# A change to a kernel

A Trainium2 kernel in raw Bass. Each change is traced through the code before it is run; then its result is given, and at the end why.

## The inputs

From the reference program:

~~~python
kernel_name = 'mk_conv_preact_d1_conv_nchw128_r2_94fca1'
~~~

The reference program's inputs, by name, type and shape:

~~~text
x: float32 [4, 64, 128, 128]
L0_conv_w_qkv: float32 [192, 64]
L0_conv_b_qkv: float32 [192]
L0_conv_w_dw: float32 [192, 1, 3, 3]
L0_conv_b_dw: float32 [192]
L0_conv_temperature: float32 [4, 1, 1]
L0_conv_w_mlp: float32 [64, 64]
L0_conv_b_mlp: float32 [64]
L0_conv_w_proj: float32 [64, 64]
L0_conv_b_proj: float32 [64]
~~~

## The kernel

This version passes the check below. Parts that the changes do not touch are left out, as marked.

~~~python
from contextlib import ExitStack
import numpy as np
import concourse.bass as bass
from concourse import mybir
ALU = mybir.AluOpType
ACT = mybir.ActivationFunctionType
F32 = mybir.dt.float32
AX_X = mybir.AxisListType.X
B, C, H, W = 4, 64, 128, 128
HEADS, WS = 4, 8
HW = WS * WS
QKV = 3 * C
P = 2 * C
PAIRS = B // 2
TAPS = 9
EPS = 1e-5
BAND = 2 * WS
BANDS = H // BAND
CHUNKS = PAIRS * BANDS
COLS = W // WS
HALF = C // 2
NW = 4 * COLS
BATCH = 4
BATCHES = COLS // BATCH
STEPS = CHUNKS * BATCHES
PATCH = WS + 2
NPATCH = PATCH * PATCH
EDGES = 9
K = NPATCH + EDGES
FIXED = NPATCH + 3
TOP = FIXED + 3
PIECE = 12
PIECES = QKV // PIECE
WIDE = 2 * BATCH
STAT_ROWS = 512 // W
STATS = H // STAT_ROWS
SPLIT = 16
GATES = 4
BLOCK = P // 4
LOOKS = (2, 2, 1, 1)
NEG = -3.0e38
TAP_ROWS = 32
PX = 2
TILES = P // TAP_ROWS
BUILDS = HW // (PX * TILES)
def band_of(n):
    return n if n < BANDS else CHUNKS - 1 - n
def rows_used(n):
    return TOP if band_of(n) == 0 else K if band_of(n) == BANDS - 1 else FIXED
def units():
    order = [("mean", 0), ("var", 0)]
    order += [("dw", 0, v) for v in range(3 * HALF // SPLIT)]
    for i in range(STEPS):
        fill = fillers(i)
        order += fill[:ahead(i)] + [("gate", j) for j in gates_in(i) if in_unit(j)] + fill[ahead(i):]
    return {name: at for at, name in enumerate(order)}
def fillers(i):
    n, a = i // BATCHES + 1, i % BATCHES
    if n == CHUNKS:
        return []
    if a < 2:
        fill = [("mix", n, g) for g in range(8 * a, 8 * a + 8)]
    else:
        fill = [("dw", n, v) for v in range(3 * (a - 2), 3 * (a - 2) + 3)]
    if (n, a) == (BANDS - 1, 0):
        fill += [("mean", 1)]
    if (n, a) == (BANDS - 1, 1):
        fill += [("var", 1)]
    return fill
def ahead(i):
    return 2 if i % BATCHES < 2 else 1
def gates_in(i):
    n, a = i // BATCHES + 1, i % BATCHES
    if a < 2:
        return (i + 2,)
    return (i + 1, i + 2) if a == 3 and n < CHUNKS else ()
def in_unit(j):
    return j > 1 and j % BATCHES == 1
def beside_scores(j):
    return j + 1 - max(j - 1, 0) // BATCHES
def gelus_in(i):
    a = i % BATCHES
    return (i, i + 1) if a == 2 else gates_in(i) if a == 3 else ()
def looks_until(i):
    return min(i // BATCHES * sum(LOOKS) + sum(LOOKS[:i % BATCHES]), STATS)
def build(nc, x, taps, hot, edges, weights, out):
    with ExitStack() as ctx:
        def sb(name, shape, dt=F32):
            return ctx.enter_context(nc.sbuf_tensor(name, shape, dt))
        def psum(name, shape):
            return ctx.enter_context(nc.psum_tensor(name, shape, F32))
        def sem(name):
            return ctx.enter_context(nc.semaphore(name))
# ... lines 94 to 97 left out
        T = sb("T", [P, BAND + 2, W + 2])
# ... lines 99 to 101 left out
        probs_t = sb("probs_t", [P, WIDE, C])
        v_t = sb("v_t", [P, BATCH * P])
# ... lines 104 to 115 left out
        at = [sum(sizes[:n]) for n in range(len(sizes) + 1)]
        ident, group_mean, mlp, proj_row, w1, other_head, b_mlp, b_proj = (
            consts[:, at[n]:at[n + 1]] for n in range(len(sizes)))
# ... lines 119 to 124 left out
        rest_ps = psum("rest_ps", [P, 4, 512])
        banks = [unit_ps, rest_ps]
        work = [unit_ps[:, 0:2], unit_ps[:, 2:4]]
        quarter = [half[:, 2 * m:2 * m + 2] for half in banks for m in range(2)]
        pair_ps = rest_ps[:, 0:2]
        turn_ps, proj_ps = pair_ps[:, :, 0:2 * P], pair_ps[:, :, 2 * P:]
        score_ps = rest_ps[:, 2:4]
# ... lines 132 to 145 left out
        full = [sem("full0"), sem("full1")]
        free = [sem("free0"), sem("free1")]
        first_full = [sem(f"first_full{m}") for m in range(4)]
        first_free = [sem(f"first_free{m}") for m in range(4)]
        half_ready = sem("half_ready")
        chain = sem("chain")
        built = sem("built")
        dw_ready = sem("dw_ready")
        first_copied = sem("first_copied")
        aggregated = sem("aggregated")
        centred = sem("centred")
        deviated = sem("deviated")
        seen_done = sem("seen_done")
        patches_ready = sem("patches_ready")
        gate_done = sem("gate_done")
        scores_done = sem("scores_done")
        v_t_done = sem("v_t_done")
        mix_done = sem("mix_done")
        proj_done = sem("proj_done")
        masked = sem("masked")
        max_ready = sem("max_ready")
        shifted = sem("shifted")
# ... lines 168 to 172 left out
        v_t_ready = sem("v_t_ready")
        gate_biased = sem("gate_biased")
        gate_ready = sem("gate_ready")
        table_loaded = sem("table_loaded")
        mixed_ready = sem("mixed_ready")
        by_row_in = [sem("by_row_in0"), sem("by_row_in1")]
        out_ready = sem("out_ready")
        number = units()
        halves = x.rearrange("(j b) c h w -> j (b c) h w", j=PAIRS)
        bands = out.rearrange("(j b) c h w -> j (b c) h w", j=PAIRS)
        def wait_full(engine, unit):
            engine.wait_ge(full[number[unit] % 2], number[unit] // 2 + 1)
        def wait_free(engine, unit):
            engine.wait_ge(free[number[unit] % 2], number[unit] // 2 + 1)
        def buffer(unit):
            return number[unit] % 2
        def projected(i):
            return proj_ps if i < STEPS - BATCHES else work[i % 2][:, :, 0:BATCH * HW]
        def band_rows(n):
            top = band_of(n) * BAND - 1
            return max(top, 0), min(top + BAND + 2, H), max(-top, 0)
        def evacuate_first(engine, copy, g):
            engine.wait_ge(first_full[g % 4], g // 4 + 1)
            copy(z[0:NPATCH, :, 4 * g:4 * g + 4].rearrange("p c (b t) -> p c b t", t=2),
                 quarter[g % 4][0:NPATCH, :, 0:2 * QKV].rearrange("p t (b c) -> p c b t", b=2)
                 ).then_inc(first_free[g % 4], 1)
        def evacuate_mix(engine, copy, n, g):
            unit = ("mix", n, g)
            wait_full(engine, unit)
            copy(z[0:NPATCH, :, 4 * g:4 * g + 4].rearrange("p c (b t) -> p c b t", t=2),
                 work[buffer(unit)][0:NPATCH, :, 0:2 * QKV].rearrange("p t (b c) -> p c b t", b=2)
                 ).then_inc(free[buffer(unit)], 1)
        def evacuate_dw(engine, copy, n, v):
            unit = ("dw", n, v)
            if n > 1:
                engine.wait_ge(v_t_done, (n - 1) * BATCHES)
            wait_full(engine, unit)
            kind, at = kind_of(v)
            copy(qkv[:, n % 2, kind, :, at:at + SPLIT],
                 work[buffer(unit)][:].rearrange("p a (c w) -> p w (a c)", w=NW)
                 ).then_inc(free[buffer(unit)], 1)
        def kind_of(v):
            return (2, 0, 1)[v // (HALF // SPLIT)], v % (HALF // SPLIT) * SPLIT
        block = ctx.enter_context(nc.Block())
        @block.sync
        def _(sp):
            def load_t(n):
                sp.wait_ge(patches_ready, n)
                lo, hi, to = band_rows(n)
                sp.dma_start(T[:, to:to + hi - lo, 1:1 + W], halves[n // BANDS, :, lo:hi, :]).then_inc(t_in, 16)
            def prefill(n):
                if n < 2:
                    sp.wait_ge(seen_done, 2 * BANDS)
                else:
                    sp.wait_ge(stored[n % 2], (n // 2) * 16)
                rows = slice(band_of(n) * BAND, (band_of(n) + 1) * BAND)
                sp.dma_start(staged[:, n % 2], halves[n // BANDS, :, rows, :]).then_inc(staged_in[n % 2], 16)
            def load_seen(i):
                for p in range(looks_until(i), looks_until(i + 1)):
                    if p >= 2:
                        sp.wait_ge(seen_done, 2 * BANDS + p - 1)
                    rows = slice(p * STAT_ROWS, (p + 1) * STAT_ROWS)
                    sp.dma_start(seen[:, p % 2], halves[1, :, rows, :]).then_inc(seen_in[p % 2], 16)
            def top_rows(which, p):
                wait_full(sp, ("dw", which * BANDS, 5))
                piece = slice(p * PIECE * NW, (p + 1) * PIECE * NW)
                sp.dma_start(z[FIXED:TOP].rearrange("p c w -> p (c w)")[:, piece],
                             edges[EDGES + 3 * which:EDGES + 3 * which + 3, piece]).then_inc(edges_in, 16)
            def to_rows(j):
                sp.wait_ge(mixed_ready, j + 1)
                if j > 1:
                    sp.wait_ge(proj_done, j - 1)
                for b in range(2):
                    for h in range(2):
                        for t in range(2):
                            here, there = 2 * (h ^ b) + t, 2 * b + h
                            sp.dma_start(by_row[there * BLOCK:(there + 1) * BLOCK, j % 2, t],
                                         gate[here * BLOCK:(here + 1) * BLOCK, j % GATES, b].rearrange(
                                             "p g y -> p (g y)")).then_inc(by_row_in[j % 2], 16)
            def store(n):
                sp.wait_ge(out_ready, (n + 1) * BATCHES)
                rows = slice(band_of(n) * BAND, (band_of(n) + 1) * BAND)
                sp.dma_start(bands[n // BANDS, :, rows, :], staged[:, n % 2]).then_inc(stored[n % 2], 16)
            for n in range(BANDS - 1):
                sp.dma_start(first[n], halves[0, :, n * BAND:(n + 1) * BAND, :]).then_inc(x_in[n], 16)
            sp.dma_start(first[-1][:, 0:BAND // 2], halves[0, :, H - BAND:H - BAND // 2, :]).then_inc(x_in[-1], 16)
            sp.dma_start(first[-1][:, BAND // 2:], halves[0, :, H - BAND // 2:, :]).then_inc(x_last, 16)
            sp.wait_ge(x_last, 16)
            sp.dma_start(z[NPATCH:K].rearrange("p c w -> p (c w)"), edges[0:EDGES]).then_inc(edges_in, 16)
            prefill(0)
            prefill(1)
            load_t(1)
            load_seen(0)
            for i in range(STEPS):
                n, a = i // BATCHES, i % BATCHES
                if i:
                    to_rows(i - 1)
                if a == 0 and n + 2 < CHUNKS:
                    load_t(n + 2)
                if a == 2 and n:
                    store(n - 1)
                if a == 3 and n and n + 1 < CHUNKS:
                    prefill(n + 1)
                load_seen(i + 1)
                if i == STEPS - BATCHES:
                    sp.wait_ge(seen_done, 2 * BANDS + STATS)
                    sp.dma_start(proj, weights[:, sum(sizes):]).then_inc(proj_in, 16)
                if a == 3 and 0 < n % BANDS < 5:
                    for p in range(4):
                        top_rows(n // BANDS, 4 * (n % BANDS - 1) + p)
            last = CHUNKS - 1
            for a in range(BATCHES):
                sp.wait_ge(out_ready, last * BATCHES + a + 1)
                columns = slice(a * BATCH * WS, (a + 1) * BATCH * WS)
                sp.dma_start(bands[PAIRS - 1, :, 0:BAND, columns],
                             staged[:, last % 2, :, columns]).then_inc(stored[last % 2], 16)
            sp.wait_ge(stored[0], 16 * (CHUNKS // 2))
            sp.wait_ge(stored[1], 16 * (CHUNKS // 2 - 1 + BATCHES))
        @block.gpsimd
        def _(pool):
            nc.gpsimd.memset(zeros[:], 0.0).then_inc(zeroed, 1)
        @block.scalar
        def _(act):
            act.dma_start(tap_w, taps).then_inc(taps_in, 16)
            act.dma_start(hot_b, hot).then_inc(hot_in, 16)
            act.dma_start(consts[:], weights[:, 0:sum(sizes)]).then_inc(consts_in, 16)
            def copy(to, of):
                return nc.scalar.activation(to, of, ACT.Copy)
            def evacuate_build(m):
                act.wait_ge(built, m + 1)
                px = PX * TILES
                copy(dw[0:K, :, m * px:(m + 1) * px].rearrange("p c (r x) -> p c r x", x=PX),
                     banks[m % 2][0:K, :, 0:PX * QKV].rearrange("p r (x c) -> p c r x", x=PX)).then_inc(dw_ready, 1)
            def deviation(pair):
                wait_free(act, ("var", pair))
                nc.scalar.activation(small[:, 3:4], small[:, 2:3], ACT.Sqrt).then_inc(deviated, 1)
            def exponent(i):
                act.wait_ge(shifted, i + 1)
                nc.scalar.activation(scores[:], scores[:], ACT.Exp).then_inc(exp_ready, 1)
            def v_up(i):
                act.wait_ge(v_t_done, i + 1)
                if i:
                    act.wait_ge(mix_done, i)
                nc.scalar.activation(v_t[:].rearrange("p (h y) -> p h y", h=2), turn_ps, ACT.Copy).then_inc(v_t_ready, 1)
            def gelu(j):
                if in_unit(j):
                    wait_free(act, ("gate", j))
                else:
                    act.wait_ge(gate_biased, beside_scores(j))
                nc.scalar.activation(gate[:, j % GATES], gate[:, j % GATES], ACT.Gelu).then_inc(gate_ready, 1)
            def exp_table(k):
                if k:
                    act.wait_ge(table_loaded, k)
                nc.scalar.activation(small[:, 7:8], zeros[:, 0:1], ACT.Exp).then_inc(table_loaded, 1)
            for m in range(BUILDS):
                evacuate_build(m)
            act.wait_ge(zeroed, 1)
            nc.scalar.activation(small[:, 6:7], zeros[:, 0:1], ACT.Sqrt)
            act.wait_ge(x_in[0], 16)
            act.wait_ge(x_in[1], 16)
            copy(T[:, 1:, 1:1 + W], loaded[:, 0:BAND + 1]).then_inc(first_copied, 1)
            deviation(0)
            for g in range(0, COLS, 2):
                evacuate_first(act, copy, g)
            evacuate_dw(act, copy, 0, 0)
            evacuate_dw(act, copy, 0, 2)
            gelu(0)
            gelu(1)
            exp_table(0)
            evacuate_dw(act, copy, 0, 4)
            tables = 1
            for i in range(STEPS):
                n, a = i // BATCHES + 1, i % BATCHES
                more = n < CHUNKS
                if a < 2:
                    early = 1 if i and a == 0 else 2
                    if i == 0 or not more:
                        v_up(i)
                    if more:
                        for g in range(early):
                            evacuate_mix(act, copy, n, 8 * a + g)
                    exponent(i)
                    if more:
                        if i and a == 0:
                            evacuate_mix(act, copy, n, 1)
                            evacuate_mix(act, copy, n, 2)
                        if i:
                            v_up(i)
                        for g in range(3 if i and a == 0 else 2, 6):
                            evacuate_mix(act, copy, n, 8 * a + g)
                if a >= 2:
                    if not more:
                        v_up(i)
                    exponent(i)
                    if more:
                        evacuate_dw(act, copy, n, 3 * a - 6)
                        v_up(i)
                if (n, a) == (BANDS - 1, 2):
                    deviation(1)
                now = gelus_in(i)
                for j in now:
                    gelu(j)
                    if more and a == 3 and j == now[0]:
                        evacuate_dw(act, copy, n, 4)
                if more and a == 3:
                    evacuate_dw(act, copy, n, 5)
                if now:
                    exp_table(tables)
                    tables += 1
# ... lines 382 to 387 left out
        def _(dve):
            links = [0]
            def copy(to, of):
                return nc.vector.tensor_copy(to, of)
            def link(ins):
                links[0] += 1
                ins.then_inc(chain, 1)
                dve.wait_ge(chain, links[0])
            def aggregate(pair):
                dve.wait_ge(seen_done, 2 * BANDS + pair * STATS)
                nc.vector.bn_aggr(mean_var[:], stats[:].rearrange("p n k -> p (n k)")).then_inc(aggregated, 1)
            def centre(pair):
                unit = ("mean", pair)
                wait_full(dve, unit)
                mean = norm[:, pair, 0:1]
                nc.vector.tensor_copy(mean, work[buffer(unit)][:, 0, 0:1]).then_inc(free[buffer(unit)], 1)
                wait_free(dve, unit)
                link(nc.vector.tensor_tensor(small[:, 0:1], mean_var[:, 0:1], mean, ALU.subtract))
                nc.vector.scalar_tensor_tensor(small[:, 1:2], small[:, 0:1], small[:, 0:1], mean_var[:, 1:2],
                                               op0=ALU.mult, op1=ALU.add).then_inc(centred, 1)
            def variance(pair):
                unit = ("var", pair)
                wait_full(dve, unit)
                nc.vector.tensor_scalar(small[:, 2:3], work[buffer(unit)][:, 0, 0:1], EPS, None,
                                        ALU.add).then_inc(free[buffer(unit)], 1)
            def normaliser(pair):
                dve.wait_ge(deviated, pair + 1)
                link(nc.vector.reciprocal(small[:, 4:5], small[:, 3:4]))
                link(nc.vector.scalar_tensor_tensor(small[:, 5:6], small[:, 4:5], small[:, 4:5], small[:, 2:3],
                                                    op0=ALU.mult, op1=ALU.mult))
                link(nc.vector.tensor_scalar(small[:, 5:6], small[:, 5:6], -0.5, 1.5, ALU.mult, ALU.add))
                link(nc.vector.tensor_tensor(norm[:, pair, 1:2], small[:, 4:5], small[:, 5:6], ALU.mult))
            def pad(edge, pair):
                size = edge.shape[1] * edge.shape[2]
                over = zeros[:, 0:size] if size <= 2 * (BAND + 2) else zeros[:, 0:1].to_broadcast([P, size])
                over = over.rearrange("p (r c) -> p r c", r=edge.shape[1])
                link(nc.vector.tensor_scalar(edge, over, norm[:, pair, 0:1], None, ALU.add))
            def pads(n):
# ... lines 426 to 440 left out
                if n > 1:
                    wait_full(dve, ("mix", n - 1, COLS - 1))
            def normalise(n, b, at=0, size=COLS):
                pair = n // BANDS
                rows = T[:, b * WS:b * WS + PATCH, at * WS:]
                line = rows.ap[1][0]
                windows = bass.AP(rows.tensor, rows.offset, [rows.ap[0], [WS, size], [line, PATCH], [1, PATCH]])
                last = nc.vector.tensor_scalar(patches[:, b, at:at + size].rearrange("p w (r c) -> p w r c", r=PATCH),
                                               windows, norm[:, pair, 0:1], norm[:, pair, 1:2], ALU.subtract, ALU.mult)
                if b == 1:
                    last.then_inc(patches_ready if at + size == COLS else half_ready, 1)
            def look(p):
                dve.wait_ge(seen_in[p % 2], (p // 2 + 1) * 16)
                nc.vector.bn_stats(stats[:, p], seen[:, p % 2]).then_inc(seen_done, 1)
            def mix(i):
                dve.wait_ge(mix_done, i + 1)
                dve.wait_ge(gate_ready, i + 1)
                held = gate[:, i % GATES].rearrange("p b g y -> p b (g y)")
                nc.vector.tensor_tensor(held, pair_ps[:, :, 0:BATCH * HW], held, ALU.mult).then_inc(mixed_ready, 1)
            def scores_up(i):
                dve.wait_ge(scores_done, i + 1)
# ... lines 462 to 464 left out
                nc.vector.tensor_tensor(scores[:].rearrange("p (h g) d -> p h g d", h=2),
                                        score_ps[:, :, 0:BATCH * C].rearrange("p h (g d) -> p h g d", d=C),
                                        other_head.unsqueeze(1).unsqueeze(1).to_broadcast(over),
                                        ALU.add).then_inc(masked, 1)
                dve.wait_ge(masked, i + 1)
                nc.vector.tensor_reduce(neg_max[:], scores[:], AX_X, ALU.max, negate=True).then_inc(max_ready, 1)
                dve.wait_ge(max_ready, i + 1)
                nc.vector.tensor_tensor(scores[:], scores[:], neg_max[:].unsqueeze(2).to_broadcast([P, WIDE, C]),
                                        ALU.add).then_inc(shifted, 1)
            def gate_up(j):
                if in_unit(j):
                    wait_full(dve, ("gate", j))
                    made, done = work[buffer(("gate", j))][:, :, 0:BATCH * HW], free[buffer(("gate", j))]
                else:
                    dve.wait_ge(gate_done, beside_scores(j))
                    made, done = turn_ps if j == 1 else gate_ps, gate_biased
                if j >= GATES:
                    dve.wait_ge(by_row_in[j % 2], 128 * ((j - GATES) // 2 + 1))
                nc.vector.tensor_tensor(
                    gate[:, j % GATES], made.rearrange("p b (g y) -> p b g y", y=HW),
                    b_mlp.unsqueeze(1).unsqueeze(1).to_broadcast([P, 2, BATCH, HW]), ALU.add).then_inc(done, 1)
            def divide(i):
                dve.wait_ge(exp_ready, i + 1)
                nc.vector.tensor_reduce(total[:], scores[:], AX_X, ALU.add).then_inc(total_ready, 1)
                dve.wait_ge(total_ready, i + 1)
                nc.vector.reciprocal(inv_total[:], total[:]).then_inc(inv_ready, 1)
                dve.wait_ge(inv_ready, i + 1)
                nc.vector.tensor_tensor(scores[:], scores[:], inv_total[:].unsqueeze(2).to_broadcast([P, WIDE, C]),
                                        ALU.mult).then_inc(probs_ready, 1)
            def turn(i):
                dve.wait_ge(probs_ready, i + 1)
                if i:
                    dve.wait_ge(mix_done, i)
                nc.vector.transpose(probs_t[:].rearrange("p w d -> p (w d)"),
                                    scores[:].rearrange("p w d -> p (w d)")).then_inc(probs_t_ready, 1)
            def residual(i):
                n, a = i // BATCHES, i % BATCHES
                dve.wait_ge(proj_done, i + 1)
                if i + 2 < STEPS:
                    dve.wait_ge(v_t_ready, i + 3)
                dve.wait_ge(staged_in[n % 2], (n // 2 + 1) * 16)
                to = staged[:, n % 2, :, a * BATCH * WS:(a + 1) * BATCH * WS].rearrange("p (b r) c -> p b r c", b=2)
                nc.vector.scalar_tensor_tensor(to, projected(i).rearrange("p b (r c) -> p b r c", r=WS),
                                               b_proj, to, op0=ALU.add, op1=ALU.add).then_inc(out_ready, 1)
            dve.wait_ge(taps_in, 16)
            wide = tap_w
# ... lines 511 to 513 left out
            for n in range(BANDS):
                dve.wait_ge(x_in[n], 16)
                for r in range(BAND // STAT_ROWS):
                    if n == BANDS - 1 and r == BAND // STAT_ROWS // 2:
                        dve.wait_ge(x_last, 16)
                    last = nc.vector.bn_stats(stats[:, n * (BAND // STAT_ROWS) + r],
                                              first[n][:, r * STAT_ROWS:(r + 1) * STAT_ROWS])
                last.then_inc(seen_done, 2)
            dve.wait_ge(consts_in, 16)
            aggregate(0)
# ... lines 524 to 534 left out
            normalise(1, 1)
            evacuate_dw(dve, copy, 0, 1)
            gate_up(0)
            gate_up(1)
            evacuate_dw(dve, copy, 0, 3)
            evacuate_dw(dve, copy, 0, 5)
            for i in range(STEPS):
                n, a = i // BATCHES + 1, i % BATCHES
                if i:
                    mix(i - 1)
                if (n, a) == (BANDS - 1, 1):
                    centre(1)
                if (n, a) == (BANDS - 1, 2):
                    variance(1)
                scores_up(i)
                now = gates_in(i)
                for j in now:
                    gate_up(j)
                if n == CHUNKS:
                    residual(i - 2)
                divide(i)
                turn(i)
                if i > 1 and n < CHUNKS:
                    residual(i - 2)
                if i == STEPS - 1:
                    residual(i - 1)
                if n < CHUNKS and a == 2:
                    evacuate_dw(dve, copy, n, 1)
                if (n, a) == (BANDS - 1, 2):
                    normaliser(1)
                if a == 2 and n + 1 < CHUNKS:
                    pads(n + 1)
                    normalise(n + 1, 0)
                if a == 3 and n + 1 < CHUNKS:
                    normalise(n + 1, 1)
                for p in range(looks_until(i), looks_until(i + 1)):
                    look(p)
                if looks_until(i) < STATS <= looks_until(i + 1):
                    aggregate(1)
            mix(STEPS - 1)
            residual(STEPS - 1)
        @block.tensor
        def _(pe):
            def take(unit):
                if number[unit] > 1:
                    pe.wait_ge(free[buffer(unit)], number[unit] // 2)
                return work[buffer(unit)]
            def build_dw(m):
                if m > 1:
                    pe.wait_ge(dw_ready, m - 1)
                for x in range(PX):
                    for r in range(TILES):
                        rows = slice(r * TAP_ROWS, (r + 1) * TAP_ROWS)
                        last = nc.tensor.matmul(banks[m % 2][0:K, r, x * QKV:(x + 1) * QKV],
                                                hot_b[rows, m * PX + x, :], tap_w[rows, 0], start=True, stop=True)
                last.then_inc(built, 1)
            def idle_products(count):
                for _ in range(count):
                    nc.tensor.matmul(rest_ps[:, 0, 0:QKV], group_mean, w1, start=True, stop=True)
            def group_mean_of(pair):
                unit = ("mean", pair)
                to = take(unit)
                pe.wait_ge(aggregated, pair + 1)
                nc.tensor.matmul(to[:, 0, 0:1], group_mean, mean_var[:, 0:1], start=True,
                                 stop=True).then_inc(full[buffer(unit)], 1)
            def group_var_of(pair):
                unit = ("var", pair)
                to = take(unit)
                pe.wait_ge(centred, pair + 1)
                nc.tensor.matmul(to[:, 0, 0:1], group_mean, small[:, 1:2], start=True,
                                 stop=True).then_inc(full[buffer(unit)], 1)
            def mix_channels(n, g):
                unit = ("mix", n, g)
                to = take(unit)
                if g == 0:
                    pe.wait_ge(patches_ready, n + 1)
                mix_group(to, g).then_inc(full[buffer(unit)], 1)
            def mix_group(to, g):
                for b in range(2):
                    for t in range(2):
                        image = slice(t * C, (t + 1) * C)
                        last = nc.tensor.matmul(
                            to[0:NPATCH, t, b * QKV:(b + 1) * QKV],
                            patches[image, b, g], w1[image],
                            start=True, stop=True)
                return last
            def mix_first(g):
                if g >= 4:
                    pe.wait_ge(first_free[g % 4], g // 4)
                if g == 0:
                    pe.wait_ge(half_ready, 1)
                    wait_free(pe, ("mean", 0))
                    wait_free(pe, ("var", 0))
                if g == COLS // 2:
                    pe.wait_ge(patches_ready, 1)
                mix_group(quarter[g % 4], g).then_inc(first_full[g % 4], 1)
            def depthwise(n, v):
                unit = ("dw", n, v)
                to = take(unit)
                if v == 0 and n == 0:
                    for m in range(4):
                        pe.wait_ge(first_free[m], COLS // 4)
                if v == 0 and n:
                    wait_free(pe, ("mix", n, COLS - 2))
                    wait_free(pe, ("mix", n, COLS - 1))
                if v == 0:
                    pe.wait_ge(edges_in, 16 * (1 + PIECES * sum(n >= m for m in (BANDS - 1, CHUNKS - 1))))
                used = rows_used(n)
                kind, at = kind_of(v)
                for m in range(SPLIT):
                    for h in range(2):
                        c = kind * C + h * HALF + at + m
                        last = nc.tensor.matmul(to[h * HW:(h + 1) * HW, m // 8, m % 8 * NW:(m % 8 + 1) * NW],
                                                dw[0:used, c, :], z[0:used, c, :], start=True, stop=True)
                last.then_inc(full[buffer(unit)], 1)
            def fill(units):
                for unit in units:
                    if unit[0] == "mix":
                        mix_channels(*unit[1:])
                    elif unit[0] == "dw":
                        depthwise(*unit[1:])
                    elif unit[0] == "mean":
                        group_mean_of(unit[1])
                    else:
                        group_var_of(unit[1])
            def qkv_of(n):
                wait_free(pe, ("dw", n, 4))
                wait_free(pe, ("dw", n, 5))
            def windows(i, g):
                at = 4 * (i % BATCHES * BATCH + g)
                return qkv[:, i // BATCHES % 2, :, at:at + 4].rearrange("p k w c -> p k (w c)")
            def side(b, h):
                return slice((h ^ b) * HW, (h ^ b) * HW + HW)
            def score(i):
                if i:
                    pe.wait_ge(masked, i)
                pe.wait_ge(gate_biased, max([2] + [beside_scores(j) for m in range(i) for j in gates_in(m)]))
                for g in range(BATCH):
                    q, k = windows(i, g)[:, 0], windows(i, g)[:, 1]
                    for b in range(2):
                        pair = slice(b * C, (b + 1) * C)
                        for h in range(2):
                            rows = slice(h * HW, (h + 1) * HW)
                            last = nc.tensor.matmul(score_ps[pair, h ^ b, g * C:(g + 1) * C], q[rows, pair], k[rows, pair],
                                                    start=True, stop=True)
                last.then_inc(scores_done, 1)
            def gates(j, i):
                to = turn_ps if j == 1 else gate_ps
                if in_unit(j):
                    to = take(("gate", j))
                elif j > 1:
                    pe.wait_ge(masked, i + 1)
                    pe.wait_ge(gate_biased, beside_scores(j) - 1)
                if j == 0 or j // BATCHES > i // BATCHES:
                    wait_free(pe, ("dw", j // BATCHES, 0))
                    wait_free(pe, ("dw", j // BATCHES, 1))
                for g in range(BATCH):
                    for b in range(2):
                        for h in range(2):
                            rows = slice(h * HW, (h + 1) * HW)
                            last = nc.tensor.matmul(to[side(b, h), b, g * HW:(g + 1) * HW],
                                                    windows(j, g)[rows, 2, b * C:(b + 1) * C], mlp[rows],
                                                    start=True, stop=True)
                if in_unit(j):
                    last.then_inc(full[buffer(("gate", j))], 1)
                else:
                    last.then_inc(gate_done, 1)
            def turn_v(i):
                if i:
                    pe.wait_ge(mixed_ready, i)
                else:
                    pe.wait_ge(gate_biased, 2)
                for g in range(BATCH):
                    v = windows(i, g)[:, 2]
                    if i % BATCHES < 2:
                        for h in range(2):
                            rows = slice(h * HW, (h + 1) * HW)
                            last = nc.tensor.matmul(turn_ps[:, h, g * HW:(g + 1) * HW], v[rows], ident[rows, rows],
                                                    start=True, stop=True)
                    else:
                        last = nc.tensor.transpose(turn_ps[:, g // 2, g % 2 * P:(g % 2 + 1) * P], v, ident)
                last.then_inc(v_t_done, 1)
            def turned(i, g, h):
                at = (h * BATCH + g) * HW if i % BATCHES < 2 else (2 * g + h) * HW
                return v_t[:, at:at + HW]
            def apply_probs(i):
                pe.wait_ge(v_t_ready, i + 1)
                pe.wait_ge(probs_t_ready, i + 1)
                if i > 1:
                    pe.wait_ge(out_ready, i - 1)
                for g in range(BATCH):
                    for h in range(2):
                        for b in range(2):
                            rows = slice(b * C, (b + 1) * C)
                            last = nc.tensor.matmul(pair_ps[side(b, h), b, g * HW:(g + 1) * HW],
                                                    probs_t[rows, (h ^ b) * BATCH + g, :], turned(i, g, h)[rows],
                                                    start=True, stop=True)
                last.then_inc(mix_done, 1)
            def project(i):
                pe.wait_ge(by_row_in[i % 2], 128 * (i // 2 + 1))
                if i < STEPS - BATCHES:
                    pe.wait_ge(mixed_ready, i + 2)
                if i:
                    pe.wait_ge(out_ready, i)
                for t in range(2):
                    for b in range(2):
                        rows = slice(b * HW, (b + 1) * HW)
                        last = nc.tensor.matmul(projected(i)[t * C:(t + 1) * C, b, :], proj_row[rows],
                                                by_row[rows, i % 2, t].rearrange("p (g r c) -> p r g c", r=WS, c=WS),
                                                start=True, stop=True)
                last.then_inc(proj_done, 1)
            def project_last(i):
                pe.wait_ge(proj_in, 16)
                pe.wait_ge(mixed_ready, i + 1)
                pe.wait_ge(out_ready, i)
                for b in range(2):
                    last = nc.tensor.matmul(projected(i)[:, b, :], proj[:, b * P:(b + 1) * P],
                                            gate[:, i % GATES, b].rearrange("p g (r c) -> p r g c", c=WS),
                                            start=True, stop=True)
                last.then_inc(proj_done, 1)
            pe.wait_ge(hot_in, 16)
            pe.wait_ge(taps_ready, 2)
            for m in range(BUILDS):
                build_dw(m)
            pe.wait_ge(dw_ready, BUILDS)
            pe.wait_ge(consts_in, 16)
            idle_products(24)
            group_mean_of(0)
            group_var_of(0)
            idle_products(6)
            for g in range(COLS):
                mix_first(g)
            for v in range(3):
                depthwise(0, v)
            gates(0, 0)
            gates(1, 0)
            for v in range(3, 6):
                depthwise(0, v)
            for i in range(STEPS):
                now, units_now = gates_in(i), fillers(i)
                if i == 0:
                    turn_v(i)
                    fill(units_now[:2])
                if i % BATCHES == 0:
                    qkv_of(i // BATCHES)
                score(i)
                fill(units_now[2:4] if i == 0 else units_now[:ahead(i)])
                for j in now:
                    gates(j, i)
                if i > 1:
                    project(i - 2)
                if i:
                    turn_v(i)
                fill(units_now[4 if i == 0 else ahead(i):])
                if i == STEPS - 1:
                    project(i - 1)
                apply_probs(i)
            project_last(STEPS - 1)
_ORDER = ("x", "taps", "hot", "edges", "weights")
def _hot():
    hot = np.zeros((TAP_ROWS, HW, K), np.float32)
    for y in range(WS):
        for x in range(WS):
            at = hot[:, y * WS + x]
            for tap in range(TAPS):
                dy, dx = divmod(tap, 3)
                at[tap, (y + dy) * PATCH + x + dx] = 1
                left, right = x == 0 and dx == 0, x == WS - 1 and dx == 2
                top, bottom = y == 0 and dy == 0, y == WS - 1 and dy == 2
                at[TAPS + tap, NPATCH:] = (1, -left, -right, -top, top and left, top and right,
                                           -bottom, bottom and left, bottom and right)
            at[2 * TAPS, NPATCH] = 1
    return hot.reshape(TAP_ROWS, BUILDS, TILES, PX, K).transpose(2, 0, 1, 3, 4).reshape(P, BUILDS * PX * K)
def _edges():
    w = np.arange(NW)
    g, b = w // 4, w // 2 % 2
    left, right, top, bottom = g == 0, g == COLS - 1, b == 0, b == 1
    top_rows = [top, top & left, top & right]
    rows = [w >= 0, left, right, *top_rows, bottom, bottom & left, bottom & right]
    rows += [w < 0] * 3 + top_rows
    return np.repeat(np.stack(rows)[:, None].astype(np.float32), QKV, 1).reshape(EDGES + 6, QKV * NW)
def _other_head():
    head = np.arange(P) % C // (C // HEADS)
    return np.where(head[:, None] == head[None, :C], 0.0, NEG).astype(np.float32)
def kernel(x, L0_conv_w_qkv, L0_conv_b_qkv, L0_conv_w_dw, L0_conv_b_dw, L0_conv_temperature, L0_conv_w_mlp,
# ... lines 820 to 822 left out
    def everywhere(row):
        return np.broadcast_to(row, (P, row.size))
# ... lines 825 to 855 left out
    for name in _ORDER:
        a = np.ascontiguousarray(arrays[name])
        given[f"in_{name}"] = a
        args.append(nc.dram_tensor(f"in_{name}", a.shape, mybir.dt.from_np(a.dtype), kind="ExternalInput").ap())
    args.append(nc.dram_tensor("out_y", (B, C, H, W), F32, kind="ExternalOutput").ap())
# ... lines 861 to 863 left out
~~~

## The check

Each version is built for the chip and then run in the instruction-level simulator with its race detector on. The run must end, and the outputs must be finite and agree with the reference within bounds. A version can fail by a data race, a semaphore race, a deadlock, NaN or inf, wrong values, a read of memory that it has not written, or a refusal by the build. The simulator fills memory that was never written with NaN and refuses most reads of bytes that still belong to an earlier tile.

## Change 1, to the kernel above

~~~diff
--- before.py
+++ after.py
@@ -53,7 +53,12 @@
     for i in range(STEPS):
         fill = fillers(i)
         order += fill[:ahead(i)] + [("gate", j) for j in gates_in(i) if in_unit(j)] + fill[ahead(i):]
+    order = [name for name in order if not aside(name)]
     return {name: at for at, name in enumerate(order)}
+def aside(unit):
+    return unit[0] == "mix" and unit[2] % 8 == 4
+def asides(i):
+    return 2 * min(i // BATCHES, CHUNKS - 1) + (min(i % BATCHES, 2) if i // BATCHES < CHUNKS - 1 else 0)
 def fillers(i):
     n, a = i // BATCHES + 1, i % BATCHES
     if n == CHUNKS:
@@ -152,6 +157,8 @@
         built = sem("built")
         dw_ready = sem("dw_ready")
         first_copied = sem("first_copied")
+        aside_full = sem("aside_full")
+        aside_free = sem("aside_free")
         aggregated = sem("aggregated")
         centred = sem("centred")
         deviated = sem("deviated")
@@ -196,6 +203,10 @@
             copy(z[0:NPATCH, :, 4 * g:4 * g + 4].rearrange("p c (b t) -> p c b t", t=2),
                  quarter[g % 4][0:NPATCH, :, 0:2 * QKV].rearrange("p t (b c) -> p c b t", b=2)
                  ).then_inc(first_free[g % 4], 1)
+        def evacuate_aside(engine, copy, i, n, g):
+            engine.wait_ge(aside_full, asides(i) + 1)
+            copy(z[0:NPATCH, :, 4 * g:4 * g + 4].rearrange("p c (b t) -> p c b t", t=2),
+                 score_ps[0:NPATCH, :, 0:2 * QKV].rearrange("p t (b c) -> p c b t", b=2)).then_inc(aside_free, 1)
         def evacuate_mix(engine, copy, n, g):
             unit = ("mix", n, g)
             wait_full(engine, unit)
@@ -269,17 +280,19 @@
                     to_rows(i - 1)
                 if a == 0 and n + 2 < CHUNKS:
                     load_t(n + 2)
-                if a == 2 and n:
-                    store(n - 1)
-                if a == 3 and n and n + 1 < CHUNKS:
-                    prefill(n + 1)
+                if a == 0 and n > 1:
+                    store(n - 2)
+                if a == 1 and n > 1:
+                    prefill(n)
+                if i == STEPS - 2:
+                    store(CHUNKS - 2)
                 load_seen(i + 1)
+                if a == 1 and 0 < n % BANDS < 5:
+                    for p in range(4):
+                        top_rows(n // BANDS, 4 * (n % BANDS - 1) + p)
                 if i == STEPS - BATCHES:
                     sp.wait_ge(seen_done, 2 * BANDS + STATS)
                     sp.dma_start(proj, weights[:, sum(sizes):]).then_inc(proj_in, 16)
-                if a == 3 and 0 < n % BANDS < 5:
-                    for p in range(4):
-                        top_rows(n // BANDS, 4 * (n % BANDS - 1) + p)
             last = CHUNKS - 1
             for a in range(BATCHES):
                 sp.wait_ge(out_ready, last * BATCHES + a + 1)
@@ -345,21 +358,19 @@
                 n, a = i // BATCHES + 1, i % BATCHES
                 more = n < CHUNKS
                 if a < 2:
-                    early = 1 if i and a == 0 else 2
                     if i == 0 or not more:
                         v_up(i)
                     if more:
-                        for g in range(early):
-                            evacuate_mix(act, copy, n, 8 * a + g)
+                        evacuate_mix(act, copy, n, 8 * a)
+                        evacuate_mix(act, copy, n, 8 * a + 1)
                     exponent(i)
                     if more:
-                        if i and a == 0:
-                            evacuate_mix(act, copy, n, 1)
-                            evacuate_mix(act, copy, n, 2)
                         if i:
                             v_up(i)
-                        for g in range(3 if i and a == 0 else 2, 6):
-                            evacuate_mix(act, copy, n, 8 * a + g)
+                        evacuate_mix(act, copy, n, 8 * a + 2)
+                        evacuate_mix(act, copy, n, 8 * a + 3)
+                        evacuate_aside(act, copy, i, n, 8 * a + 4)
+                        evacuate_mix(act, copy, n, 8 * a + 5)
                 if a >= 2:
                     if not more:
                         v_up(i)
@@ -550,11 +561,11 @@
                 now = gates_in(i)
                 for j in now:
                     gate_up(j)
-                if n == CHUNKS:
+                if n == CHUNKS and not now:
                     residual(i - 2)
                 divide(i)
                 turn(i)
-                if i > 1 and n < CHUNKS:
+                if i > 1 and (n < CHUNKS or now):
                     residual(i - 2)
                 if i == STEPS - 1:
                     residual(i - 1)
@@ -588,9 +599,9 @@
                         last = nc.tensor.matmul(banks[m % 2][0:K, r, x * QKV:(x + 1) * QKV],
                                                 hot_b[rows, m * PX + x, :], tap_w[rows, 0], start=True, stop=True)
                 last.then_inc(built, 1)
-            def idle_products(count):
+            def idle_products(to, count):
                 for _ in range(count):
-                    nc.tensor.matmul(rest_ps[:, 0, 0:QKV], group_mean, w1, start=True, stop=True)
+                    nc.tensor.matmul(to[:, 0, 0:QKV], group_mean, w1, start=True, stop=True)
             def group_mean_of(pair):
                 unit = ("mean", pair)
                 to = take(unit)
@@ -609,6 +620,10 @@
                 if g == 0:
                     pe.wait_ge(patches_ready, n + 1)
                 mix_group(to, g).then_inc(full[buffer(unit)], 1)
+            def mix_aside(i, g):
+                pe.wait_ge(masked, i + 1)
+                pe.wait_ge(gate_biased, max(beside_scores(j) for m in range(i + 1) for j in gates_in(m)))
+                mix_group(score_ps, g).then_inc(aside_full, 1)
             def mix_group(to, g):
                 for b in range(2):
                     for t in range(2):
@@ -647,9 +662,11 @@
                         last = nc.tensor.matmul(to[h * HW:(h + 1) * HW, m // 8, m % 8 * NW:(m % 8 + 1) * NW],
                                                 dw[0:used, c, :], z[0:used, c, :], start=True, stop=True)
                 last.then_inc(full[buffer(unit)], 1)
-            def fill(units):
+            def fill(i, units):
                 for unit in units:
-                    if unit[0] == "mix":
+                    if aside(unit):
+                        mix_aside(i, unit[2])
+                    elif unit[0] == "mix":
                         mix_channels(*unit[1:])
                     elif unit[0] == "dw":
                         depthwise(*unit[1:])
@@ -668,6 +685,8 @@
             def score(i):
                 if i:
                     pe.wait_ge(masked, i)
+                if asides(i):
+                    pe.wait_ge(aside_free, asides(i))
                 pe.wait_ge(gate_biased, max([2] + [beside_scores(j) for m in range(i) for j in gates_in(m)]))
                 for g in range(BATCH):
                     q, k = windows(i, g)[:, 0], windows(i, g)[:, 1]
@@ -705,18 +724,10 @@
                 else:
                     pe.wait_ge(gate_biased, 2)
                 for g in range(BATCH):
-                    v = windows(i, g)[:, 2]
-                    if i % BATCHES < 2:
-                        for h in range(2):
-                            rows = slice(h * HW, (h + 1) * HW)
-                            last = nc.tensor.matmul(turn_ps[:, h, g * HW:(g + 1) * HW], v[rows], ident[rows, rows],
-                                                    start=True, stop=True)
-                    else:
-                        last = nc.tensor.transpose(turn_ps[:, g // 2, g % 2 * P:(g % 2 + 1) * P], v, ident)
+                    last = nc.tensor.transpose(turn_ps[:, g // 2, g % 2 * P:(g % 2 + 1) * P], windows(i, g)[:, 2], ident)
                 last.then_inc(v_t_done, 1)
-            def turned(i, g, h):
-                at = (h * BATCH + g) * HW if i % BATCHES < 2 else (2 * g + h) * HW
-                return v_t[:, at:at + HW]
+            def turned(g, h):
+                return v_t[:, (2 * g + h) * HW:(2 * g + h + 1) * HW]
             def apply_probs(i):
                 pe.wait_ge(v_t_ready, i + 1)
                 pe.wait_ge(probs_t_ready, i + 1)
@@ -727,7 +738,7 @@
                         for b in range(2):
                             rows = slice(b * C, (b + 1) * C)
                             last = nc.tensor.matmul(pair_ps[side(b, h), b, g * HW:(g + 1) * HW],
-                                                    probs_t[rows, (h ^ b) * BATCH + g, :], turned(i, g, h)[rows],
+                                                    probs_t[rows, (h ^ b) * BATCH + g, :], turned(g, h)[rows],
                                                     start=True, stop=True)
                 last.then_inc(mix_done, 1)
             def project(i):
@@ -758,10 +769,10 @@
                 build_dw(m)
             pe.wait_ge(dw_ready, BUILDS)
             pe.wait_ge(consts_in, 16)
-            idle_products(24)
+            idle_products(rest_ps, 24)
             group_mean_of(0)
             group_var_of(0)
-            idle_products(6)
+            idle_products(rest_ps, 6)
             for g in range(COLS):
                 mix_first(g)
             for v in range(3):
@@ -772,20 +783,25 @@
                 depthwise(0, v)
             for i in range(STEPS):
                 now, units_now = gates_in(i), fillers(i)
+                last_chunk = i // BATCHES == CHUNKS - 1
                 if i == 0:
                     turn_v(i)
-                    fill(units_now[:2])
+                    fill(i, units_now[:2])
                 if i % BATCHES == 0:
                     qkv_of(i // BATCHES)
                 score(i)
-                fill(units_now[2:4] if i == 0 else units_now[:ahead(i)])
+                fill(i, units_now[2:4] if i == 0 else units_now[:ahead(i)])
+                if last_chunk:
+                    turn_v(i)
                 for j in now:
                     gates(j, i)
                 if i > 1:
                     project(i - 2)
-                if i:
+                if i and not last_chunk:
                     turn_v(i)
-                fill(units_now[4 if i == 0 else ahead(i):])
+                fill(i, units_now[4 if i == 0 else ahead(i):])
+                if last_chunk:
+                    idle_products(work[(i + 1) % 2], 9)
                 if i == STEPS - 1:
                     project(i - 1)
                 apply_probs(i)
~~~

### Trace

1. Hunks in order.
- `units()` drops `("mix", n, 4)` and `("mix", n, 12)`; `aside` and `asides` are new.
- New semaphores `aside_full` and `aside_free`.
- `evacuate_aside`: ACT reads `score_ps` (rest_ps banks 2 and 3) and writes z.
- SP: `store`, `prefill` and `top_rows` move to other steps.
- ACT: mix evacuations are reordered, with the aside fifth.
- DVE: `residual` moves after `turn` at steps 60 and 61.
- PE: `idle_products` takes a target; `mix_aside`, `fill(i, …)` and a wait in `score`.
- `turn_v` always transposes; `turned` has one layout.
- Last chunk: `turn_v(i)` moves ahead of `gates` and `project(i - 2)`, and idle products go into `work`.

2. Counts of asides. CHUNKS is 16, BATCHES 4, STEPS 64. Asides occur at steps with i % 4 < 2 and i // 4 < 15. `asides(0)=0`, `asides(1)=1`, `asides(2)=asides(3)=2`, `asides(4)=2`, `asides(29)=15`, `asides(60)=30`. These equal the asides before step i. `evacuate_aside` waits for `asides(i) + 1`, the matching increment.

3. Can the aside overwrite scores or a gate still being read? `gate_ps` is defined in left-out lines, but the waits treat it as lying beside the scores. `mix_aside` waits for `masked >= i + 1` and for `gate_biased` over all gates through step i. At i=0 that is `beside_scores(2)=3`, and `gates(2, 0)` is issued before `units_now[4:]`, which begins with g=4. At i=4 gate 6 gives 7-1=6; gate 5 lies in a unit and is not counted. DVE is therefore done with both banks. Afterwards `pe.wait_ge(aside_free, asides(i))` in `score` holds PE until ACT has read. Later gates follow that score on PE, and later DVE reads follow their products. Closed.

4. Does depthwise read z before the aside copy lands? `depthwise(n, 0)` waits for mix 14 and 15, whose counts no longer include g=4 and 12. It runs at a=2, after `score(i)`, which has waited for `asides(4c+2)=2c+2`. At i=2 that is 2, at i=58 it is 30. Both copies precede it. Mix 14 and 15 still have adjacent numbers, hence opposite buffers, as do dw 4 and 5. Closed by the score wait.

5. Could the unit order deadlock? PE at step 1: score, mix 8 and 9, gate 3, turn_v, then 10, 11, aside 12, 13, 14, 15. ACT: 8, 9, exponent, v_up, 10, 11, aside, 13. The evacuation of 14 and 15 is in left-out lines that the change does not touch. `mix_aside` needs DVE's `scores_up(i)` and `gate_up(j)`; the latter needs `to_rows(j-4)`, that is `to_rows(i-2)`, which SP issues at its step i-1. Nothing waits back on the aside.

6. SP moves. `store(n - 2)` at a=0 covers 0..13, and `store(CHUNKS - 2)` at i=62 covers 14. `prefill(n)` at a=1 covers 2..15. `prefill(2)` needs `stored[0] >= 16`, supplied by `store(0)` at SP step 8. `prefill(15)` needs 112, from stores 1,3,…,13, the last at step 60. `residual(4n)` runs at DVE step 4n+2, while prefill needs only `to_rows(4n)`, hence `mix(4n)` at DVE step 4n+1, before it. `store(14)` needs `out_ready >= 60`, met by `residual(59)` at DVE step 61. Final totals 16*8 and 16*(7+4) match.

7. `top_rows` at a=1: pieces for which=0 go at steps 5, 9, 13, 17, ahead of chunk 7's depthwise at step 26. For which=1 they go at 37..49, ahead of step 58. Each waits for `("dw", 0, 5)` or `("dw", 8, 5)` to be full, so the last reader of the old rows is done. Fine.

8. `turn_v`: transpose g lands at (g//2)*256 + (g%2)*128, which is 128*g, and half h adds 64. `turned` reads `(2 * g + h) * HW`, the same column. All indices agree, and the operands are those of the former else branch.

9. Idle products. Step 60 writes `work[1]`, 61 `work[0]`, 62 `work[1]`, 63 `work[0]`. All units are freed: `qkv_of(15)` waits for dw 4 and 5, and dw 5 shares the buffer of gate 61. `project(60)` fills `work[0]` at step 62; the idle write there at 63 follows `project(61)`, which waits for `out_ready >= 61`, so `residual(60)` has read. No clash.

10. `turn_v` early in the last chunk. `turn_ps` is `pair_ps[:, :, 0:2 * P]` and `proj_ps` is `pair_ps[:, :, 2 * P:]`: columns 0..255 and 256..511 of the same two banks. At i=60 PE issues `turn_v(60)`, `gates(62, 60)`, then `project(58)`. Since 58 < 60, `projected(58)` is `proj_ps`. ACT's `v_up(60)` starts once `v_t_done >= 61` and reads `turn_ps` in those banks. Is `project(58)` held until that read ends?

11. Its waits: `by_row_in[0] >= 3840` (rows of step 58), `mixed_ready >= 60` (mix(59)), and `out_ready >= 58` (residual(57)). None follows `v_up(60)`. The gate between waits for `masked >= 61` and for `gate_biased` up to the previous gate; both come from DVE, and `scores_up(60)` as printed has no dependence on `v_up(60)`. The first wait for `v_t_ready >= 61` on PE is in `apply_probs(60)`, after `project(58)`. Hence PE may write banks 0 and 1 while ACT reads them.

12. Before the change `project(i - 2)` preceded `turn_v(i)`, so ACT's read started after it. The Trainium skill's page "PSUM — Partial Sum Buffer" says a TensorE write and a ScalarE read of one bank and quadrant collide even on disjoint columns, with no arbitration. Step 61 repeats this with `project(59)`. From step 62 the projection goes to `work`, so the overlap ends. The moved residuals remain ordered by `v_t_ready >= i + 1`.

13. Weighing. The aside, store and transpose changes close. The one fault is the unordered pair `project(58)` and `v_up(60)` in banks 0 and 1, a possible overlap decided by schedule, at disjoint bytes. No deadlock or wrong index competes with it. The forecast is a data race by PSUM bank conflict in the last chunk; the doubt is whether the `masked` wait happens to delay PE past ACT's read in the simulated schedule.

Verdict before the run: it fails with a data race (chance of passing: 27 in 100).

### Result

The version failed with a data race.

~~~text
PsumBankConflict: PSUM bank conflict (core 0): PE WRITE(rest_ps) and the earlier Activation READ(rest_ps) both use PSUM bank 4, partitions 0-31, and nothing orders them: the earlier instruction is Activation instruction #555 and engine PE is only synchronized with Activation instructions through #553.
Prior Instruction I-2162 : ACT Activation wait:S[mix_done]>=60 out=[dt.float32@v_t_set:[[512, 128], [1, 512]]] in=[dt.float32@rest_ps_set:[[2048, 128], [512, 2], [1, 256]], 0, 1, 0] func=ActivationFunctionType.Copy  update:S[v_t_ready]++1
Current Instruction I-13013 :  PE Matmult wait:S[out_ready]>=58 out=[dt.float32@rest_ps_set+256:[[2048, 64], [1, 256]]] in=[dt.float32@by_row_set:[[1024, 64], [8, 8], [64, 4], [1, 8]], dt.float32@consts_set+320:[[705, 64], [1, 64]]] start_tensor_calc=True stop_tensor_calc=True tile_size=(64, 64) tile_position=(0, 0) 
~~~

## Trying a fix

Steps 10 to 12 of the trace hold. Activation instruction #555 is `v_up(60)`, with `mix_done>=60`; the Matmult with `out_ready>=58` at `rest_ps_set+256` is `project(58)`. PE knows Activation only through #553. `project(59)` and `v_up(61)` repeat the slip, so both projections need `v_t_ready`.

~~~diff
--- before.py
+++ after.py
@@ -746,4 +746,6 @@
                 if i < STEPS - BATCHES:
                     pe.wait_ge(mixed_ready, i + 2)
+                if STEPS - BATCHES - 2 <= i < STEPS - BATCHES:
+                    pe.wait_ge(v_t_ready, i + 3)
                 if i:
                     pe.wait_ge(out_ready, i)
~~~

`project(58)` now waits for `v_t_ready >= 61` and `project(59)` for 62, so each write follows ACT's read. No cycle arises: PE has issued `turn_v(60)` or `turn_v(61)` before, and `v_up` comes ahead of `exponent` on ACT. From step 62 the projections lie in `work`. The remaining risk is a second fault in the last two steps, which the run never judged, where idle products and projections share `work`; the recounted waits order them. Chance of passing: 88 in 100.

The patched version passed the check.

The run confirms that the two waits order `project(58)` and `project(59)` after ACT's reads; it was not made on a chip. The patch cures the fault and gives up only that overlap. Issuing `turn_v(i)` after `project(i - 2)` at steps 60 and 61 would also serve, but takes back part of the change.

## Why change 1 failed

The deciding rule is in the Trainium skill's page "PSUM — Partial Sum Buffer": a TensorE write and a ScalarE read of one bank and quadrant collide even at disjoint columns, with an error and wrong read data, so an overlap on a chip would do harm (not run). Before the change `project(i - 2)` came before `turn_v(i)`: the `v_t_done` wait put `v_up(i)` after it, and the wait in the residual covered `v_up(i - 1)`.

The trace in hindsight. Steps 10 and 11 decided it, and they hold. The recount agrees: `by_row_in[0]` 3840 is 128 * 30, `asides(60)` is 30, and `beside_scores(6)` is 6.

Step 13's doubt, whether the `masked` wait delays PE enough, is settled: the check judges by synchronisation, not by the simulated schedule. Step 12's repeat with `project(59)` was not reported, but follows from the code: `out_ready` 59 reaches only `v_up(60)`. The patched version orders that write too, though no run tested it alone.

Steps 3, 5 and 11 rested partly on left-out lines: `gate_ps`, the evacuation of mix 14 and 15, and part of `scores_up`. The passing run supports the closing of steps 3 and 5, and the message bears out step 11. Apart from that repeat the trace named no other fault, and the passing run showed none.

To carry over. When a change reorders two TensorE writes that share a PSUM bank and a quadrant of 32 partitions, find which wait orders the later write after the other engine's read of the earlier one, even when their columns are disjoint.
